# A change to a kernel

A Trainium2 kernel in raw Bass. Each change is traced through the code before it is run; then its result is given, and at the end why.

## The inputs

From the reference program:

~~~python
kernel_name = 'mk_hybrid_d4_jaxref_r8_f7e7f6'
~~~

The reference program's inputs, by name, type and shape:

~~~text
L0_attn_a_x: float32 [8, 256, 128]
L0_attn_a_ln1_w: float32 [6, 128]
L0_attn_a_ln1_b: float32 [6, 128]
L0_attn_a_wq: float32 [6, 128, 128]
L0_attn_a_wk: float32 [6, 128, 128]
L0_attn_a_wv: float32 [6, 128, 128]
L0_attn_a_wo: float32 [6, 128, 128]
L0_attn_a_bo: float32 [6, 128]
L0_attn_a_ln2_w: float32 [6, 128]
L0_attn_a_ln2_b: float32 [6, 128]
L0_attn_a_w1: float32 [6, 128, 512]
L0_attn_a_w2: float32 [6, 512, 128]
L0_attn_b_Wq: float32 [1, 128, 128]
L0_attn_b_Wk: float32 [1, 128, 128]
L0_attn_b_Wv: float32 [1, 128, 128]
L0_attn_b_Wg: float32 [128, 128]
L0_attn_b_Wo: float32 [128, 128]
L0_attn_b_gn_gamma: float32 [128]
L0_attn_b_gn_beta: float32 [128]
L0_ffn_wqkv: float32 [2, 128, 1536]
L0_ffn_q_scale: float32 [2, 64]
L0_ffn_k_scale: float32 [2, 64]
L0_ffn_wo: float32 [2, 512, 128]
L0_ffn_ln_g: float32 [2, 128]
L0_ffn_ln_b: float32 [2, 128]
L0_ffn_w1: float32 [2, 128, 682]
L0_ffn_b1: float32 [2, 682]
L0_ffn_w2: float32 [2, 341, 128]
L0_ffn_b2: float32 [2, 128]
L1_attn_a_ln1_g: float32 [128]
L1_attn_a_ln1_b: float32 [128]
L1_attn_a_ln2_g: float32 [128]
L1_attn_a_ln2_b: float32 [128]
L1_attn_a_rms_in_w: float32 [128]
L1_attn_a_Wq: float32 [128, 128]
L1_attn_a_Wk: float32 [128, 128]
L1_attn_a_Wv: float32 [128, 256]
L1_attn_a_conv_q_w: float32 [128, 4]
L1_attn_a_conv_k_w: float32 [128, 4]
L1_attn_a_conv_v_w: float32 [256, 4]
L1_attn_a_Wa: float32 [128, 4]
L1_attn_a_dt_bias: float32 [4]
L1_attn_a_A_log: float32 [4]
L1_attn_a_Wb: float32 [128, 4]
L1_attn_a_Wg: float32 [128, 256]
L1_attn_a_o_norm_w: float32 [64]
L1_attn_a_Wo: float32 [256, 128]
L1_attn_a_W2: float32 [128, 128]
L1_attn_a_b2: float32 [128]
L1_attn_b_w: float32 [128, 512]
L1_attn_b_u: float32 [128, 512]
L1_attn_b_bias: float32 [512]
L1_ffn_W: float32 [128, 128]
L1_ffn_b: float32 [128]
L1_ffn_lora_down: float32 [4, 100]
L1_ffn_lora_up: float32 [50, 4]
L1_ffn_down_aux: float32 [100, 128]
L1_ffn_up_aux: float32 [128, 50]
L2_attn_a_w_in: float32 [128, 256]
L2_attn_a_b_in: float32 [256]
L2_attn_a_w_gx: float32 [8, 32, 16]
L2_attn_a_b_gx: float32 [128]
L2_attn_a_w_ga: float32 [8, 32, 16]
L2_attn_a_b_ga: float32 [128]
L2_attn_a_a_real_param: float32 [128]
L2_attn_a_a_imag_param: float32 [128]
L2_attn_a_w_out: float32 [256, 128]
L2_attn_a_b_out: float32 [128]
L2_attn_b_W_qkv: float32 [384, 128]
L2_attn_b_b_qkv: float32 [384]
L2_ffn_W_r: float32 [128, 128]
L2_ffn_W_k: float32 [128, 128]
L2_ffn_W_v: float32 [128, 128]
L2_ffn_mu_r: float32 [128]
L2_ffn_mu_k: float32 [128]
L3_attn_a_in_proj_w: float32 [512, 128]
L3_attn_a_in_proj_b: float32 [512]
L3_attn_a_conv_w: float32 [256, 4]
L3_attn_a_conv_b: float32 [256]
L3_attn_a_A_log: float32 [16, 256]
L3_attn_a_D: float32 [256]
L3_attn_a_x_proj_w: float32 [96, 256]
L3_attn_a_dt_proj_w: float32 [256, 64]
L3_attn_a_dt_proj_b: float32 [256]
L3_attn_a_out_proj_w: float32 [128, 256]
L3_attn_a_out_proj_b: float32 [128]
L3_attn_b_W_q: float32 [128, 128]
L3_attn_b_W_k: float32 [128, 128]
L3_attn_b_W_v: float32 [128, 128]
L3_attn_b_W_o: float32 [128, 128]
L3_ffn_Wc: float32 [128, 32, 4]
L3_ffn_bc: float32 [32, 4]
L3_ffn_W1: float32 [32, 4, 128, 32]
L3_ffn_b1: float32 [32, 4, 32]
L3_ffn_W2: float32 [32, 4, 128, 32]
L3_ffn_b2: float32 [32, 4, 128]
~~~

## The kernel

This version passes the check below. Parts that the changes do not touch are left out, as marked.

~~~python
from contextlib import ExitStack
import numpy as np
import concourse.bass as bass
from concourse import mybir
F32 = mybir.dt.float32
ALU = mybir.AluOpType
ACT = mybir.ActivationFunctionType
AX = mybir.AxisListType.X
P = 128
SEQS = 8
LEN = 256
TOK = SEQS * LEN
W = 512
NJ = TOK // W
SPW = W // LEN
TPW = W // P
# ... lines 17 to 22 left out
    def signals(self, names, prefix=""):
        sems = [self.nc.alloc_semaphore(f"{self.name}_{prefix}{s}") for s in names.split()]
        self.sems += sems
        return sems
    def sb(self, name, shape):
        return self.stack.enter_context(self.nc.sbuf_tensor(f"{self.name}_{name}", shape, F32))
# ... lines 29 to 34 left out
def toks(j, w=W):
    return slice(j * w, (j + 1) * w)
class LayerNorm:
    def __init__(self, K, st, prefix, affine=False):
        self.K, self.affine = K, affine
# ... lines 40 to 42 left out
        self.xc, self.sq = K.ln_xc, K.ln_sq
    def pe(self, pe, k, src, wait_src, wait_var_bank=None):
        nc, K = self.K.nc, self.K
# ... lines 46 to 92 left out
    def __init__(self, K, st, groups, heads, dv, scale, prefix="att_", sim_banks=lambda g: 2 * (g % 2),
                 moved_banks=4, o_bank=lambda g: 6 + g % 2):
        self.K, self.groups, self.G, self.dv, self.scale = K, groups, heads, dv, scale
# ... lines 96 to 105 left out
        flat = self.K.ps[:, b:b + 2, :].rearrange("p b n -> p (b n)")
# ... lines 107 to 197 left out
def linear_attention_stage(K, depth=6):
    nc = K.nc
    HD, HEADS, CH = 16, 8, 4
    st = Stage(nc, "linattn")
# ... lines 202 to 205 left out
     st.x_done) = st.signals(
# ... lines 207 to 209 left out
    outer = LayerNorm(K, st, "outer_")
# ... lines 211 to 213 left out
    wq, wk, wv, wo = (wa[:, toks(i, P)] for i in range(4))
# ... lines 215 to 411 left out
def window_attention_stage(K, tag):
    nc = K.nc
    DEPTH, DH, GH, QC = 2, 64, 4, 4
    NB = 4
    LAG = 2
    HID = 341
    HC = [(0, 128), (128, 128), (256, HID - 256)]
    st = Stage(nc, f"window{tag}")
# ... lines 420 to 422 left out
     st.sh2_low, st.sh2_high, st.hid_a, st.hid_g, st.gelu_done, st.hid_done, st.mlp_ready, st.x_done) = st.signals(
# ... lines 424 to 427 left out
    outer = LayerNorm(K, st, "outer_")
# ... lines 429 to 438 left out
    wo = [wa[:, o + c * P:o + (c + 1) * P] for c in range(QC)]
# ... lines 440 to 462 left out
    seqs = lambda ap: ap.rearrange("p (s n) -> p s n", n=LEN)
# ... lines 464 to 484 left out
    v_bank = lambda n, t: (5, 6, 4, 5)[t] if n else (6, 7, 0, 1)[t]
# ... lines 486 to 815 left out
    st = Stage(nc, "retention")
# ... lines 817 to 819 left out
     st.out_ready, st.x_done) = st.signals(
# ... lines 821 to 823 left out
    outer = LayerNorm(K, st, "outer_")
    wt = st.sb("wt", [P, K.d["retention_w"].shape[1]])
    wq, wk, wv, wg, wo = (wt[:, toks(i, P)] for i in range(5))
# ... lines 827 to 940 left out
def gated_delta_stage(K):
    nc = K.nc
    H, KD, VD, CC, PAD = 4, 32, 64, 2, 3
# ... lines 944 to 946 left out
    st = Stage(nc, "delta")
# ... lines 948 to 958 left out
     st.w2_ready, st.gelu, st.x_sum, st.x_done) = st.signals(
# ... lines 960 to 967 left out
    outer = LayerNorm(K, st, "outer_")
    inner = LayerNorm(K, st, "inner_", affine=True)
    wt = st.sb("wt", [P, K.d["delta_w"].shape[1]])
# ... lines 971 to 973 left out
    wo = [wt[:, toks(6 + i, P)] for i in range(2)]
# ... lines 975 to 978 left out
    conv_w = [[wt[:, o + 4 * c + k:o + 4 * c + k + 1] for k in range(4)] for c in range(4)]
    o += 16
    ln1g, ln1b, ln2g, ln2b, rms_w, b2, onw = (wt[:, o + i:o + i + 1] for i in range(7))
    upto, after = ct[:, 0:P], ct[:, P:2 * P]
# ... lines 983 to 987 left out
    xi = [st.sb(f"xi{i}", [P, SEQS, LEN + PAD]) for i in range(2)]
# ... lines 989 to 1000 left out
    gam, nt, pt, xm, xt, ym = (st.sb(n, [P, 2, H, P]) for n in ("gam", "nt", "pt", "xm", "xt", "ym"))
# ... lines 1002 to 1005 left out
    seqs = lambda ap: ap.rearrange("p (s n) -> p s n", n=LEN)
# ... lines 1007 to 1011 left out
    with nc.Block() as block:
# ... lines 1013 to 1017 left out
        def _(pe):
# ... lines 1019 to 1081 left out
            with pe.Fori(0, SEQS) as b:
# ... lines 1083 to 1088 left out
                for u in range(2):
                    for a in range(2):
                        for i in range(H):
                            rows = slice(KD * i, KD * i + KD)
# ... lines 1093 to 1174 left out
        def _(act):
# ... lines 1176 to 1257 left out
            for c in range(CC):
                for j in range(NJ):
                    act.wait_ge(st.on_ready, at(c, j))
                    nc.scalar.activation((K.ln_xc, K.ln_sq)[c][:, toks(j)], K.ps[:, 4 * c + j, :], ACT.Ln,
                                         scale=1.0 / VD, bias=K.eps_rms).then_inc(st.on_log, 1)
# ... lines 1263 to 1449 left out
def lora_linear_stage(K, tag):
    nc = K.nc
    st = Stage(nc, f"lora{tag}")
    (st.w_ready, st.t1_ready, st.t1_copied, st.t2_ready, st.t2_copied, st.delta_ready,
     st.weff_ready, st.out_ready, st.x_done) = st.signals(
        "w_ready t1_ready t1_copied t2_ready t2_copied delta_ready weff_ready out_ready x_done")
    outer = LayerNorm(K, st, "outer_")
    wt = st.sb("wt", [P, K.d["lora_w"].shape[1]])
    w_t, down_t, down_aux, up_t, upaux_t, bias = (
# ... lines 1459 to 1504 left out
def lstm_stage(K):
    nc = K.nc
    st = Stage(nc, "lstm")
    (st.w_ready, st.gates_ready, st.gates_done, st.tanh_done, st.c_part, st.c_new, st.c_tanh,
     st.h_ready) = st.signals(
        "w_ready gates_ready gates_done tanh_done c_part c_new c_tanh h_ready")
    outer = LayerNorm(K, st, "outer_")
    wt = st.sb("wt", [P, K.d["lstm_w"].shape[1]])
    w = [wt[:, toks(g, P)] for g in range(4)]
    u = [wt[:, 512 + P * g:512 + P * (g + 1)] for g in range(4)]
    bias = [wt[:, 1024 + g:1025 + g] for g in range(4)]
# ... lines 1516 to 1519 left out
    hs = st.sb("hs", [P, SEQS, LEN])
# ... lines 1521 to 1581 left out
    st = Stage(nc, "lru")
# ... lines 1583 to 1586 left out
     st.rot_d, st.rotated, st.scanned, st.out_ready, st.x_done, st.hrot_done) = st.signals(
# ... lines 1588 to 1591 left out
    outer = LayerNorm(K, st, "outer_")
    wt = st.sb("wt", [P, K.d["lru_w"].shape[1]])
# ... lines 1594 to 1758 left out
def channel_mix_stage(K, tag):
    nc = K.nc
    st = Stage(nc, f"chmix{tag}")
    (st.w_ready, st.omm_ready, st.prev_ready, st.prev_edge, st.mixed, st.r_ready, st.r_gate,
     st.k_ready, st.k_relu, st.k_sq, st.v_ready, st.out_gated, st.x_done) = st.signals(
        "w_ready omm_ready prev_ready prev_edge mixed r_ready r_gate k_ready k_relu k_sq v_ready "
        "out_gated x_done")
    outer = LayerNorm(K, st, "outer_")
    wt = st.sb("wt", [P, K.d["chmix_w"].shape[1]])
# ... lines 1768 to 1775 left out
    with nc.Block() as block:
# ... lines 1777 to 1780 left out
        def _(pe):
# ... lines 1782 to 1789 left out
            for j in range(NJ):
                pe.wait_ge(st.k_sq, j + 1)
                nc.tensor.matmul(K.ps[:, 4 + j, :], wv, ka[:, toks(j)], start=True, stop=True).then_inc(st.v_ready, 1)
        @block.scalar
        def _(act):
# ... lines 1795 to 1797 left out
            for j in range(NJ):
                for i in range(2):
                    act.wait_ge(outer.norm_ready, at(0, j))
                    seqs = h[:, toks(j)].rearrange("p (s n) -> p s n", n=LEN)
# ... lines 1802 to 1815 left out
        def _(dve):
# ... lines 1817 to 1822 left out
            for j in range(NJ):
                dve.wait_ge(outer.norm_ready, at(0, j))
# ... lines 1825 to 1828 left out
            for j in range(NJ):
                dve.wait_ge(st.v_ready, j + 1)
# ... lines 1831 to 1833 left out
            for j in range(NJ):
                dve.wait_ge(st.out_gated, j + 1)
                nc.vector.tensor_tensor(K.x[:, toks(j)], K.x[:, toks(j)], r[:, toks(j)], ALU.add)\
                    .then_inc(st.x_done, 1)
# ... lines 1838 to 1842 left out
def causal_attention_stage(K):
    nc = K.nc
    st = Stage(nc, "causal")
    (st.w_ready, st.qk_ready, st.qk_done, st.v_ready, st.v_copied, st.o_turned, st.x_done) = st.signals(
        "w_ready qk_ready qk_done v_ready v_copied o_turned x_done")
    outer = LayerNorm(K, st, "outer_")
    wt = st.sb("wt", [P, K.d["causal_w"].shape[1]])
    wq, wk, wv = (wt[:, toks(i, P)] for i in range(3))
    bias = [wt[:, 384 + i:385 + i] for i in range(3)]
# ... lines 1852 to 1855 left out
    for s in range(SEQS):
        for t in range(2):
# ... lines 1858 to 1860 left out
            groups.append(([(q, k)], t + 1, K.causal[:, LEN * t:LEN * t + (t + 1) * P], v,
                           o[:, toks(2 * s + t, P)].unsqueeze(1)))
    att = Attention(K, st, groups, 1, P, float(P) ** -0.5)
    with nc.Block() as block:
# ... lines 1865 to 1868 left out
        def _(pe):
            outer.pe(pe, 0, K.x, lambda j: None)
            pe.wait_ge(st.w_ready, 16)
            for i, w in enumerate((wq, wk)):
                for j in range(NJ):
                    pe.wait_ge(outer.norm_ready, at(0, j))
                    nc.tensor.matmul(K.ps[:, 4 * i + j, :], w, K.h[:, toks(j)], start=True, stop=True)\
                        .then_inc(st.qk_ready, 1)
            for j in range(NJ):
# ... lines 1878 to 1881 left out
                mm.then_inc(st.v_ready, 1)
# ... lines 1883 to 1886 left out
            for j in range(NJ):
                for t in range(TPW):
                    mm = nc.tensor.transpose(K.ps[:, j, toks(t, P)], o[:, toks(TPW * j + t, P)], K.ident)
                mm.then_inc(st.o_turned, 1)
        @block.scalar
        def _(act):
# ... lines 1893 to 1895 left out
            for i in range(2):
                for j in range(NJ):
                    act.wait_ge(st.qk_ready, at(i, j))
                    nc.scalar.activation(qk[:, i, toks(j)], K.ps[:, 4 * i + j, :], ACT.Identity, bias=bias[i])\
                        .then_inc(st.qk_done, 1)
            for j in range(NJ):
                act.wait_ge(st.v_ready, j + 1)
                nc.scalar.activation(vt[:, toks(j)], K.ps[:, j, :], ACT.Copy).then_inc(st.v_copied, 1)
            att.act(act, 0)
        @block.vector
        def _(dve):
# ... lines 1907 to 1909 left out
            for j in range(NJ):
                dve.wait_ge(st.o_turned, j + 1)
                nc.vector.scalar_tensor_tensor(K.x[:, toks(j)], K.ps[:, j, :], bias[2], K.x[:, toks(j)],
                                               ALU.add, ALU.add).then_inc(st.x_done, 1)
    st.end()
# ... lines 1915 to 1936 stand in the diff
    wo = [wt[:, o + P * c:o + P * (c + 1)] for c in range(CC)]
    o += 256
    a_log = wt[:, o:o + CC * NS]
    o += CC * NS
    conv_w = [[wt[:, o + 4 * c + k:o + 4 * c + k + 1] for k in range(4)] for c in range(CC)]
    o += 8
    in_b = [wt[:, o + i:o + i + 1] for i in range(4)]
    conv_b, d_skip, dt_b = ([wt[:, o + 4 + 2 * i + c:o + 5 + 2 * i + c] for c in range(CC)] for i in range(3))
# ... lines 1945 to 1967 stand in the diff
            pe.wait_ge(st.w_ready, 16)
            pe.wait_ge(outer.log_ready, NJ)
            for j in range(NJ):
                pe.wait_ge(outer.norm_ready, at(0, j))
                for i in range(4):
                    b = 4 * (j % 2) + i
                    if j >= 2:
                        pe.wait_ge(st.x_in, 2 * (j - 1))
                        pe.wait_ge(st.z_done, 2 * (j - 1))
                    nc.tensor.matmul(K.ps[:, b, :], win[i], K.h[:, toks(j)], start=True, stop=True)\
# ... lines 1978 to 2011 stand in the diff
            nc.scalar.preload_act_table_set("natural_log_exp_and_others")
            outer.act(act, 0)
            act.wait_ge(st.w_ready, 16)
            nc.scalar.activation(flat(a2[:, 0]), a_log, ACT.Exp).then_inc(st.a_exp, 1)
            act.wait_ge(outer.norm_ready, NJ)
            for j in range(NJ):
                for c in range(CC):
# ... lines 2019 to 2091 stand in the diff
            dve.wait_ge(st.w_ready, 16)
            dve.wait_ge(st.a_exp, 1)
            nc.vector.tensor_scalar(flat(a2[:, 0]), flat(a2[:, 0]), -1.0, None, ALU.mult).then_inc(st.a_neg, 1)
            dve.wait_ge(st.a_neg, 1)
            nc.vector.tensor_scalar(flat(a2[:, 1]), flat(a2[:, 0]), -1e-6, None, ALU.is_gt).then_inc(st.a_tiny, 1)
            dve.wait_ge(st.a_tiny, 1)
            nc.vector.tensor_scalar(flat(a2[:, 2]), flat(a2[:, 1]), -1.0, 1.0, ALU.mult, ALU.add).then_inc(st.a_keep, 1)
            dve.wait_ge(st.a_keep, 1)
            nc.vector.tensor_tensor(flat(a2[:, 2]), flat(a2[:, 2]), flat(a2[:, 0]), ALU.mult).then_inc(st.a_keep, 1)
            dve.wait_ge(st.a_keep, 2)
            nc.vector.tensor_tensor(flat(a2[:, 2]), flat(a2[:, 2]), flat(a2[:, 1]), ALU.add).then_inc(st.a_safe, 1)
            dve.wait_ge(st.a_safe, 1)
            nc.vector.reciprocal(flat(a2[:, 2]), flat(a2[:, 2])).then_inc(st.a_inv, 1)
            dve.wait_ge(outer.norm_ready, NJ)
            for j in range(NJ):
                for c in range(CC):
# ... lines 2108 to 2182 stand in the diff
    nc = K.nc
    HEADS, DH, GH = 16, 8, 4
    ROUNDS = 2
    st = Stage(nc, "rope")
    (st.w_ready, st.lin_ready, st.rot_cos, st.rot_sin, st.rotated, st.v_ready, st.v_copied,
     st.q_copied, st.q_head, st.o_turned, st.o_moved, st.proj_ready, st.x_done, st.heads_read,
     st.first_kv) = st.signals(
        "w_ready lin_ready rot_cos rot_sin rotated v_ready v_copied q_copied q_head o_turned "
        "o_moved proj_ready x_done heads_read first_kv")
    outer = LayerNorm(K, st, "outer_")
    wt = st.sb("wt", [P, K.d["rope_w"].shape[1]])
    wqk = [[wt[:, toks(i, P)] for i in (0, 1)], [wt[:, toks(i, P)] for i in (2, 3)]]
    wv, wo = wt[:, 512:640], wt[:, 640:768]
# ... lines 2196 to 2215 left out
    with nc.Block() as block:
# ... lines 2217 to 2220 left out
        def _(pe):
            outer.pe(pe, 0, K.x, lambda j: None)
            pe.wait_ge(st.w_ready, 16)
            for i in range(2):
                for j in range(NJ):
                    pe.wait_ge(outer.norm_ready, at(0, j))
# ... lines 2227 to 2232 left out
            for j in range(NJ):
# ... lines 2234 to 2236 left out
                mm.then_inc(st.v_ready, 1)
# ... lines 2238 to 2252 left out
        def _(act):
            nc.scalar.preload_act_table_set("natural_log_exp_and_others")
            outer.act(act, 0)
            for j in range(NJ):
                act.wait_ge(st.v_ready, j + 1)
                nc.scalar.activation(vt[:, toks(j)], K.ps[:, 4 + j, :], ACT.Copy).then_inc(st.v_copied, 1)
# ... lines 2259 to 2265 left out
            for j in range(NJ):
                act.wait_ge(st.o_turned, j + 1)
                nc.scalar.activation(ot[:, toks(j)], K.ps[:, j, :], ACT.Copy).then_inc(st.o_moved, 1)
# ... lines 2269 to 2296 left out
        def _(dve):
            outer.dve(dve, 0, K.x, K.h)
            dve.wait_ge(st.w_ready, 16)
            for i in range(2):
                for j in range(NJ):
                    b = (NJ * i + j) % 2
                    n = NJ * i + j
                    seqs = lambda ap: ap.rearrange("p (s n) -> p s n", n=LEN)
# ... lines 2305 to 2327 left out
def switch_stage(K, tag):
# ... lines 2329 to 2334 left out
    st = Stage(nc, f"switch{tag}")
# ... lines 2336 to 2338 left out
     st.y_ready, st.x_done) = st.signals(
# ... lines 2340 to 2342 left out
    outer = LayerNorm(K, st, "outer_")
    wt = st.sb("wt", [P, K.d["switch_w"].shape[1]])
    w1 = st.sb("w1", [P, ES, GT])
    w2 = st.sb("w2", [P, NQ, P])
    wc, b2, b1, bc, tie = wt[:, 0:128], wt[:, 128:256], wt[:, 256:288], wt[:, 288:289], wt[:, 289:321]
# ... lines 2348 to 2357 left out
    with nc.Block() as block:
# ... lines 2359 to 2382 left out
        def _(pe):
# ... lines 2384 to 2397 left out
            for j in range(NJ):
# ... lines 2399 to 2402 left out
                for t in range(TPW):
                    for g in range(4):
                        rows, tile = slice(32 * g, 32 * g + 32), toks(TPW * j + t, P)
# ... lines 2406 to 2417 left out
            for c in range(4):
# ... lines 2419 to 2421 left out
                for q in range(8):
                    for r in range(4):
                        rows = slice(32 * r, 32 * r + 32)
# ... lines 2425 to 2506 left out
def build(nc, d, out):
    K = Kernel()
    K.nc, K.d = nc, d
    stored = nc.alloc_semaphore("output_stored")
    with ExitStack() as ctx:
        def sb(name, shape):
            return ctx.enter_context(nc.sbuf_tensor(name, shape, F32))
        K.ps = ctx.enter_context(nc.psum_tensor("ps", [P, 8, W], F32))
        K.x = sb("x", [P, TOK])
        K.y = sb("y", [P, TOK])
        K.h = sb("h", [P, TOK])
        K.ln_xc = sb("ln_xc", [P, TOK])
        K.ln_sq = sb("ln_sq", [P, TOK])
        consts = sb("consts", [P, d["consts"].shape[1]])
        K.mean_mat = consts[:, 0:128]
        K.ident = consts[:, 128:256]
        K.head_mask16 = consts[:, 256:384]
        K.half_ones = consts[:, 384:512]
        K.causal = consts[:, 512:1024]
        K.banded = consts[:, 1024:1536]
        K.gamma_row = consts[:, 1536:1792]
        K.gamma_col = consts[:, 1792:1794]
        K.eps_ln = consts[:, 1794:1795]
        K.eps_gn = consts[:, 1795:1796]
        K.eps_rms = consts[:, 1796:1797]
        K.ln_shift = consts[:, 1797:1798]
        K.one = consts[:, 1798:1799]
        st = Stage(nc, "load")
        (st.loaded, st.moved, st.copied) = st.signals(
            "loaded moved copied")
# ... lines 2537 to 2558 left out
        st = Stage(nc, "store")
        (st.moved, st.copied) = st.signals(
            "moved copied")
# ... lines 2562 to 2632 left out
def _xpos_tables():
    f32 = np.float32
    half = np.arange(0, 64, 2, dtype=f32)
# ... lines 2636 to 2639 left out
    scale = (base[None, :] ** ((t - f32(LEN // 2)) / f32(32))[:, None]).astype(f32)
    angle, scale = (np.tile(z, (1, 4)).T for z in (angle, scale))
# ... lines 2642 to 2660 left out
def _arrays(v):
# ... lines 2662 to 2670 left out
    half = np.arange(512) ^ 32
    a["window_tabs"] = _xpos_tables()
    layers, mlps = [], []
    for l in range(2):
        wqkv = g("wqkv")[l]
        cols = []
        for i in range(2):
            w = wqkv[:, 512 * i:512 * (i + 1)]
            for c in range(4):
                cols += [w[:, toks(c, P)], w[:, half][:, toks(c, P)]]
        cols += [wqkv[:, 1024:1536], _chunks(g("wo")[l])]
        for name in ("q_scale", "k_scale"):
            scale = np.tile(g(name)[l], 8)
            cols += [_columns(scale[:P]), _columns(scale[half][:P])]
# ... lines 2685 to 2694 left out
    rows = lambda w: np.broadcast_to(w[None, :], (P, len(w)))
    a["delta_w"] = np.concatenate([
        g("Wq"), g("Wk"), g("Wv"), g("Wg"), _chunks(g("Wo")), g("W2"), g("Wa"), g("Wb"), rows(g("dt_bias")),
        rows(g("A_log")), g("conv_q_w"), g("conv_k_w"), _chunks(g("conv_v_w")),
# ... lines 2699 to 2702 left out
    lora = np.zeros((P, 439), np.float32)
# ... lines 2704 to 2711 left out
    a["lstm_w"] = np.concatenate([g("w"), g("u"), _columns(g("bias"))], 1)
# ... lines 2713 to 2721 left out
    swap = np.arange(P) ^ 1
    a["rope_w"] = np.concatenate([g("W_q").T, g("W_q").T[:, swap], g("W_k").T, g("W_k").T[:, swap],
                                  g("W_v").T, g("W_o").T, _rope_tables()], 1)
    g = lambda n: v["L3_attn_a_" + n]
    a["mamba_w"] = np.concatenate([
# ... lines 2727 to 2732 stand in the diff
    a["switch_w"] = np.concatenate([g("Wc").reshape(P, P), g("b2").reshape(P, P), b1, _columns(g("bc").reshape(P)), tie],
                                   1)
    a["switch_w1"] = g("W1").transpose(2, 0, 1, 3).reshape(P, -1)
    a["switch_w2"] = g("W2").reshape(32, 4, P, 32).transpose(1, 3, 0, 2).reshape(P, -1)
    return {n: np.ascontiguousarray(x) for n, x in a.items()}
def kernel(**inputs):
# ... lines 2739 to 2742 left out
    d = {n: nc.dram_tensor(f"in_{n}", a.shape, mybir.dt.from_np(a.dtype), kind="ExternalInput").ap()
         for n, a in arrays.items()}
    out = nc.dram_tensor("out", (SEQS, LEN, P), F32, kind="ExternalOutput").ap()
    build(nc, d, out)
    r = _run(nc, [{f"in_{n}": a for n, a in arrays.items()}], core_ids=[0])
    return r.results[0]["out"]
~~~

## The check

Each version is built for the chip and then run in the instruction-level simulator with its race detector on. The run must end, and the outputs must be finite and agree with the reference within bounds. A version can fail by a data race, a semaphore race, a deadlock, NaN or inf, wrong values, a read of memory that it has not written, or a refusal by the build. The simulator fills memory that was never written with NaN and refuses most reads of bytes that still belong to an earlier tile.

## Change 1, to the kernel above

~~~diff
--- before.py
+++ after.py
@@ -1915,22 +1915,32 @@
 def mamba_stage(K):
     nc = K.nc
     NS, DTR, CC, PAD = 16, 64, 2, 3
+    HALVES, HT, SH = 2, TOK // 2, SEQS // 2
+    TH = HT // P
+    STEPS = HALVES * NS * CC
+    LAG = 3
     st = Stage(nc, "mamba")
-    (st.w_ready, st.in_ready, st.x_in, st.edge, st.z_done, st.conv, st.conved, st.silu_done,
-     st.xdbl_ready, st.xdbl_copied, st.dt_ready, st.dt_biased, st.dt_abs, st.dt_exp, st.sp_w,
-     st.sp_rest, st.sp_most, st.sp_log, st.dt_done, st.a_exp, st.a_neg, st.a_tiny, st.a_keep,
-     st.a_safe, st.a_inv, st.picked, st.bc_ready, st.abar_done, st.less_one, st.bx_done, st.bx1_done, st.b_used, st.cut,
-     st.scanned, st.c_used, st.summed, st.y_d, st.y_gated, st.out_ready, st.x_done, st.zeroed) = st.signals(
-        "w_ready in_ready x_in edge z_done conv conved silu_done xdbl_ready xdbl_copied dt_ready "
-        "dt_biased dt_abs dt_exp sp_w sp_rest sp_most sp_log dt_done a_exp a_neg a_tiny a_keep a_safe "
-        "a_inv picked bc_ready abar_done less_one bx_done bx1_done b_used cut scanned c_used summed y_d y_gated "
-        "out_ready x_done zeroed")
+    (st.w_ready, st.step_ready, st.in_ready, st.x_in, st.edge, st.z_done, st.conv, st.conved, st.silu_done,
+     st.xdbl_ready, st.xd_copied, st.c_copied, st.cb_done, st.xt_turned, st.xt_copied, st.b_turned, st.b_copied,
+     st.dt_ready, st.dt_biased, st.dt_abs, st.dt_exp, st.sp_w, st.sp_rest, st.sp_most, st.sp_log, st.dt_done,
+     st.a_exp, st.a_neg, st.a_tiny, st.a_keep, st.a_safe, st.a_inv, st.inv_turned, st.inv_copied, st.diag_done,
+     st.skip_ready, st.skip_done, st.c_stored, st.c_loaded0, st.c_loaded1, st.c_loaded2, st.c_loaded3,
+     st.m_ready, st.a_ready, st.v_ready, st.scanned, st.cg_ready, st.y_added, st.y_skip, st.y_gated, st.out_ready,
+     st.x_done) = st.signals(
+        "w_ready step_ready in_ready x_in edge z_done conv conved silu_done xdbl_ready xd_copied c_copied cb_done "
+        "xt_turned xt_copied b_turned b_copied dt_ready dt_biased dt_abs dt_exp sp_w sp_rest sp_most sp_log dt_done "
+        "a_exp a_neg a_tiny a_keep a_safe a_inv inv_turned inv_copied diag_done skip_ready skip_done c_stored "
+        "c_loaded0 c_loaded1 c_loaded2 c_loaded3 m_ready a_ready v_ready scanned cg_ready y_added y_skip y_gated "
+        "out_ready x_done")
+    c_loaded = [st.c_loaded0, st.c_loaded1, st.c_loaded2, st.c_loaded3]
     outer = LayerNorm(K, st, "outer_")
     wt = st.sb("wt", [P, K.d["mamba_w"].shape[1]])
+    step = st.sb("step", [P, P + 1])
     o = 0
     win = [wt[:, toks(i, P)] for i in range(4)]
     o += 512
-    wx = [wt[:, o + 96 * c:o + 96 * (c + 1)] for c in range(CC)]
+    wx = [wt[:, o + 96 * c:o + 96 * c + DTR + NS] for c in range(CC)]
+    wc = [wt[:, o + 96 * c + DTR + NS:o + 96 * (c + 1)] for c in range(CC)]
     o += 192
     wdt = [wt[0:DTR, o + P * c:o + P * (c + 1)] for c in range(CC)]
     o += 256
@@ -1945,23 +1955,48 @@
     out_b = wt[:, o + 10:o + 11]
     xi = st.sb("xi", [P, CC, SEQS, LEN + PAD])
     xc = st.sb("xc", [P, CC, TOK])
-    xd = st.sb("xd", [96, TOK])
+    xt = st.sb("xt", [P, 2 * TH, CC * P])
+    xd = st.sb("xd", [DTR + NS, TOK])
     dt = st.sb("dt", [P, CC, TOK])
     ab = st.sb("ab", [P, CC, TOK])
     bx = st.sb("bx", [P, CC, TOK])
-    yy = st.sb("yy", [P, CC, TOK])
     a2 = st.sb("a2", [P, 3, CC, NS])
-    acol = st.sb("acol", [P, 2, 2, CC])
-    selb = st.sb("selb", [96, 2, 2, P])
+    inv_t = st.sb("inv_t", [DTR + NS, CC * P])
+    diag = st.sb("diag", [P, CC * NS, P])
+    b_tm = st.sb("b_tm", [P, 2 * TH, NS])
+    m = st.sb("m", [P, 2, TH, P + 1])
+    cd = m.rearrange("p n t w -> p (n t w)")
+    cb = K.ln_sq
+    skip = [xi[:, c].rearrange("p s n -> p (s n)") for c in range(CC)]
+    cbr = st.sb("cbr", [P, 4, HT])
     z = [K.y, st.sb("z1", [P, TOK])]
-    ab1 = st.sb("ab1", [P, TOK])
-    hs = [[K.ln_xc, K.ln_sq], [K.h, st.sb("h1", [P, TOK])]]
+    rows = slice(DTR, DTR + NS)
     flat = lambda ap: ap.rearrange("p c n -> p (c n)")
     seqs = lambda ap: ap.rearrange("p (s n) -> p s n", n=LEN)
+    half = lambda H: slice(H * HT, (H + 1) * HT)
+    a_buf = lambda k: ab[:, (k % 4) // 2, toks(k % 2, HT)]
+    g_buf = lambda k: bx[:, (k % 4) // 2, toks(k % 2, HT)]
+    cg_buf = lambda k: (K.h, K.ln_xc)[(k % 4) // 2][:, toks(k % 2, HT)]
+    v_bank = lambda k: 4 + 2 * (k % 2)
+    y_bank = lambda c: 2 * c
+    dram_c = nc.dram_tensor("mamba_c", (NS, TOK), F32, kind="Internal").ap()
+    parts = [(k // (NS * CC), (k // CC) % NS, k % CC) for k in range(STEPS)]
     with nc.Block() as block:
         @block.sync
         def _(sp):
             sp.dma_start(wt[:, :], K.d["mamba_w"]).then_inc(st.w_ready, 16)
+            sp.dma_start(step[:, :], K.d["mamba_step"]).then_inc(st.step_ready, 16)
+            for H in range(HALVES):
+                sp.wait_ge(st.c_copied, 2 * (H + 1))
+                sp.dma_start(dram_c[:, half(H)], cd[rows, half(H)]).then_inc(st.c_stored, 16)
+            for n in range(HALVES * NS):
+                H, s = n // NS, n % NS
+                if s == 0:
+                    sp.wait_ge(st.c_stored, 16 * (H + 1))
+                if n >= 4:
+                    sp.wait_ge(st.cg_ready, CC * (n - 3))
+                sp.dma_start(cbr[:, n % 4, :], dram_c[s:s + 1, half(H)].partition_broadcast(P))\
+                    .then_inc(c_loaded[n % 4], 16)
         @block.tensor
         def _(pe):
             outer.pe(pe, 0, K.x, lambda j: None)
@@ -1978,34 +2013,86 @@
                         .then_inc(st.in_ready, 1)
             pe.wait_ge(st.x_in, 2 * NJ)
             pe.wait_ge(st.z_done, 2 * NJ)
-            pe.wait_ge(st.silu_done, 2)
-            for j in range(NJ):
+            pe.wait_ge(st.a_inv, 1)
+            for c in range(CC):
+                mm = nc.tensor.transpose(K.ps[0:NS, 7, toks(c, P)], a2[:, 2, c, :], K.ident)
+            mm.then_inc(st.inv_turned, 1)
+            for H in range(HALVES):
+                pe.wait_ge(st.silu_done, CC * (H + 1))
+                if H:
+                    pe.wait_ge(st.dt_biased, 2 * CC * H)
+                for j in range(2 * H, 2 * H + 2):
+                    for c in range(CC):
+                        nc.tensor.matmul(K.ps[0:DTR + NS, j % 2, :], wx[c], xc[:, c, toks(j)],
+                                         start=(c == 0), stop=(c == 1))
+                    for c in range(CC):
+                        mm = nc.tensor.matmul(K.ps[rows, 2 + j % 2, :], wc[c], xc[:, c, toks(j)],
+                                              start=(c == 0), stop=(c == 1))
+                    mm.then_inc(st.xdbl_ready, 1)
+                pe.wait_ge(st.inv_copied, 1)
+                if H:
+                    pe.wait_ge(st.skip_done, CC * H)
+                for i in range(4):
+                    for t in range(2):
+                        for c in range(CC):
+                            mm = nc.tensor.transpose(K.ps[:, 4 + i, toks(CC * t + c, P)],
+                                                     xc[:, c, toks(TH * H + 2 * i + t, P)], K.ident)
+                    mm.then_inc(st.xt_turned, 1)
+                for j in range(2 * H, 2 * H + 2):
+                    pe.wait_ge(st.xd_copied, j + 1)
+                    pe.wait_ge(st.cb_done, j + 1)
+                    pe.wait_ge(st.c_copied, j + 1)
+                pe.wait_ge(st.xt_copied, 4 * H + 1)
+                for t in range(TH):
+                    mm = nc.tensor.transpose(K.ps[:, 4, toks(t, NS)], xd[rows, toks(TH * H + t, P)],
+                                             K.ident[rows, rows])
+                mm.then_inc(st.b_turned, 1)
+                for j in range(2 * H, 2 * H + 2):
+                    for c in range(CC):
+                        nc.tensor.matmul(K.ps[:, 2 * (j % 2) + c, :], wdt[c], xd[0:DTR, toks(j)], start=True, stop=True)\
+                            .then_inc(st.dt_ready, 1)
+                pe.wait_ge(st.xt_copied, 4 * H + 4)
                 for c in range(CC):
-                    mm = nc.tensor.matmul(K.ps[0:96, j, :], wx[c], xc[:, c, toks(j)], start=(c == 0), stop=(c == 1))
-                mm.then_inc(st.xdbl_ready, 1)
-            for j in range(NJ):
-                pe.wait_ge(st.xdbl_copied, j + 1)
+                    if c:
+                        pe.wait_ge(st.b_copied, H + 1)
+                    for w in range(2):
+                        mm = nc.tensor.matmul(K.ps[:, (6, 4)[c] + w, :], inv_t[rows, toks(c, P)],
+                                              cb[rows, toks(2 * H + w)], start=True, stop=True)
+                    mm.then_inc(st.skip_ready, 1)
+            pe.wait_ge(st.dt_biased, 2 * CC * HALVES)
+            pe.wait_ge(st.skip_done, CC * HALVES)
+            pe.wait_ge(st.diag_done, 1)
+            for k in range(STEPS + LAG):
+                if k < STEPS:
+                    H, s, c = parts[k]
+                    pe.wait_ge(st.m_ready, k // CC + 1)
+                    if k >= 2:
+                        pe.wait_ge(st.scanned, k - 1)
+                    for q in range(SH):
+                        out = K.ps[:, v_bank(k) + q // 2, :]
+                        at0 = LEN * (q % 2)
+                        nc.tensor.matmul(out[:, at0:at0 + P + 1], xt[:, TH * H + 2 * q, toks(c, P)],
+                                         m[:, (k // CC) % 2, 2 * q, :], start=(q % 2 == 0), stop=False,
+                                         skip_group_check=True)
+                        mm = nc.tensor.matmul(out[:, at0 + P:at0 + LEN], xt[:, TH * H + 2 * q + 1, toks(c, P)],
+                                              m[:, (k // CC) % 2, 2 * q + 1, 0:P], start=False, stop=True,
+                                              skip_group_check=True)
+                    mm.then_inc(st.v_ready, 1)
+                if k >= LAG:
+                    i = k - LAG
+                    H, s, c = parts[i]
+                    pe.wait_ge(st.cg_ready, i + 1)
+                    if H and s == 0:
+                        pe.wait_ge(st.y_skip, c + 1)
+                    for w in range(2):
+                        mm = nc.tensor.matmul(K.ps[:, y_bank(c) + w, :], diag[:, c * NS + s, :],
+                                              cg_buf(i)[:, toks(w)], start=(s == 0), stop=(s == NS - 1),
+                                              skip_group_check=True)
+                    mm.then_inc(st.y_added, 1)
+            for j in range(NJ):
+                pe.wait_ge(st.y_gated, CC * (j // 2 + 1))
                 for c in range(CC):
-                    b = 4 + (2 * j + c) % 4
-                    if j >= 2:
-                        pe.wait_ge(st.dt_biased, 2 * j + c - 3)
-                    nc.tensor.matmul(K.ps[:, b, :], wdt[c], xd[0:DTR, toks(j)], start=True, stop=True)\
-                        .then_inc(st.dt_ready, 1)
-            pe.wait_ge(st.dt_biased, 2 * NJ)
-            with pe.Fori(0, NS // 2) as m:
-                for u in range(2):
-                    k = m * 2 + u
-                    pe.wait_ge(st.picked, k + 1)
-                    for i in range(2):
-                        pe.wait_ge((st.b_used, st.c_used)[i], k * CC + CC)
-                        for j in range(NJ):
-                            mm = nc.tensor.matmul(K.ps[:, 4 * i + j, :], selb[:, u, i, :], xd[:, toks(j)],
-                                                  start=True, stop=True)
-                        mm.then_inc(st.bc_ready, 1)
-            for j in range(NJ):
-                pe.wait_ge(st.y_gated, CC)
-                for c in range(CC):
-                    mm = nc.tensor.matmul(K.ps[:, j, :], wo[c], yy[:, c, toks(j)], start=(c == 0), stop=(c == 1))
+                    mm = nc.tensor.matmul(K.ps[:, 4 + j, :], wo[c], dt[:, c, toks(j)], start=(c == 0), stop=(c == 1))
                 mm.then_inc(st.out_ready, 1)
         @block.scalar
         def _(act):
@@ -2019,73 +2106,72 @@
                     act.wait_ge(st.in_ready, 4 * j + 3 + c)
                     nc.scalar.activation(z[c][:, toks(j)], K.ps[:, 4 * (j % 2) + 2 + c, :], ACT.Silu,
                                          bias=in_b[2 + c]).then_inc(st.z_done, 1)
-            for c in range(CC):
-                act.wait_ge(st.conved, c + 1)
-                nc.scalar.activation(xc[:, c, :], xc[:, c, :], ACT.Silu).then_inc(st.silu_done, 1)
-            for j in range(NJ):
-                act.wait_ge(st.xdbl_ready, j + 1)
-                nc.scalar.activation(xd[:, toks(j)], K.ps[0:96, j, :], ACT.Copy).then_inc(st.xdbl_copied, 1)
-            for j in range(NJ):
+            act.wait_ge(st.inv_turned, 1)
+            nc.scalar.activation(inv_t[rows, :], K.ps[0:NS, 7, 0:CC * P], ACT.Copy).then_inc(st.inv_copied, 1)
+            for H in range(HALVES):
                 for c in range(CC):
-                    act.wait_ge(st.dt_ready, 2 * j + c + 1)
-                    nc.scalar.activation(dt[:, c, toks(j)], K.ps[:, 4 + (2 * j + c) % 4, :], ACT.Identity,
-                                         bias=dt_b[c]).then_inc(st.dt_biased, 1)
+                    act.wait_ge(st.conved, CC * H + c + 1)
+                    nc.scalar.activation(xc[:, c, half(H)], xc[:, c, half(H)], ACT.Silu).then_inc(st.silu_done, 1)
+            for H in range(HALVES):
+                for j in range(2 * H, 2 * H + 2):
+                    act.wait_ge(st.xdbl_ready, j + 1)
+                    nc.scalar.activation(xd[:, toks(j)], K.ps[0:DTR + NS, j % 2, :], ACT.Copy).then_inc(st.xd_copied, 1)
+                for j in range(2 * H, 2 * H + 2):
+                    for c in range(CC):
+                        act.wait_ge(st.dt_ready, CC * j + c + 1)
+                        nc.scalar.activation(dt[:, c, toks(j)], K.ps[:, 2 * (j % 2) + c, :], ACT.Identity,
+                                             bias=dt_b[c]).then_inc(st.dt_biased, 1)
             nc.scalar.preload_act_table_set("natural_log_exp_and_others")
-            act.wait_ge(st.dt_biased, 2 * NJ)
-            for c in range(CC):
-                nc.scalar.activation(ab[:, c, :], dt[:, c, :], ACT.Abs).then_inc(st.dt_abs, 1)
-                act.wait_ge(st.dt_abs, c + 1)
-                nc.scalar.activation(ab[:, c, :], ab[:, c, :], ACT.Exp, scale=-1.0).then_inc(st.dt_exp, 1)
-            for c in range(CC):
-                act.wait_ge(st.sp_rest, c + 1)
-                nc.scalar.activation(bx[:, c, :], bx[:, c, :], ACT.Ln).then_inc(st.sp_log, 1)
-            act.wait_ge(st.dt_done, CC)
-            with act.Fori(0, NS // 2) as m:
-                for u in range(2):
-                    k = m * 2 + u
-                    for c in range(CC):
-                        act.wait_ge(st.picked, k + 1)
-                        act.wait_ge(st.scanned, k * CC + c + 1)
-                        nc.scalar.activation(ab[:, c, :], dt[:, c, :], ACT.Exp, scale=acol[:, u, 0, c:c + 1])\
-                            .then_inc(st.abar_done, 1)
-                    act.wait_ge(st.abar_done, k * CC + CC)
-                    act.wait_ge(st.bx1_done, k + 1)
-                    nc.scalar.activation(ab1[:, :], ab[:, 1, :], ACT.Copy, bias=-1.0).then_inc(st.less_one, 1)
+            for H in range(HALVES):
+                act.wait_ge(st.dt_biased, 2 * CC * (H + 1))
+                for c in range(CC):
+                    n = CC * H + c
+                    nc.scalar.activation(ab[:, c, half(H)], dt[:, c, half(H)], ACT.Abs).then_inc(st.dt_abs, 1)
+                    act.wait_ge(st.dt_abs, n + 1)
+                    nc.scalar.activation(ab[:, c, half(H)], ab[:, c, half(H)], ACT.Exp, scale=-1.0).then_inc(st.dt_exp, 1)
+                for c in range(CC):
+                    n = CC * H + c
+                    act.wait_ge(st.sp_rest, n + 1)
+                    nc.scalar.activation(bx[:, c, half(H)], bx[:, c, half(H)], ACT.Ln).then_inc(st.sp_log, 1)
+            act.wait_ge(st.step_ready, 16)
+            act.wait_ge(st.c_stored, 16 * HALVES)
+            act.wait_ge(st.b_copied, HALVES)
+            act.wait_ge(st.dt_done, CC * HALVES)
+            def build(n):
+                H, s = n // NS, n % NS
+                if n >= 2:
+                    act.wait_ge(st.v_ready, CC * (n - 1))
+                for t in range(TH):
+                    w = P + 1 - t % 2
+                    a = nc.scalar.activation(m[:, n % 2, t, 0:w], step[:, 0:w], ACT.Copy,
+                                             scale=b_tm[:, TH * H + t, s:s + 1])
+                a.then_inc(st.m_ready, 1)
+            build(0)
+            for n in range(HALVES * NS):
+                for c in range(CC):
+                    k = CC * n + c
+                    H, s = n // NS, n % NS
+                    if k >= 4:
+                        act.wait_ge(st.scanned, k - 3)
+                    nc.scalar.activation(a_buf(k), dt[:, c, half(H)], ACT.Exp, scale=a2[:, 0, c, s:s + 1])\
+                        .then_inc(st.a_ready, 1)
+                if n + 1 < HALVES * NS:
+                    build(n + 1)
         @block.gpsimd
         def _(pool):
             nc.gpsimd.memset(xi[:, :, :, 0:PAD], 0.0).then_inc(st.edge, 1)
             pool.wait_ge(st.a_inv, 1)
-            pool.wait_ge(st.dt_done, CC)
-            pool.wait_ge(st.zeroed, 1)
-            def pick(k, u):
-                for i in range(2):
-                    nc.gpsimd.tensor_copy(selb[:, u, i, :],
-                                          K.ident[0:96, bass.ds(k + (DTR + NS * i), 1)].to_broadcast([96, P]))
-                    p = nc.gpsimd.tensor_copy(acol[:, u, i, :].unsqueeze(2), a2[:, 2 * i, :, bass.ds(k, 1)])
-                p.then_inc(st.picked, 1)
-            def grow(k):
-                pool.wait_ge(st.less_one, k + 1)
-                pool.wait_ge(st.b_used, k * CC + (CC + 1))
-                nc.gpsimd.tensor_tensor(bx[:, 1, :], bx[:, 1, :], ab1[:, :], ALU.mult).then_inc(st.bx1_done, 1)
-            def add_to_y(k, u):
-                for c in range(CC):
-                    pool.wait_ge(st.c_used, k * CC + CC + (c + 1))
-                    pool.wait_ge(st.summed, k * CC + CC + (c + 1))
-                    nc.gpsimd.tensor_tensor(yy[:, c, :], yy[:, c, :], hs[u][c][:, :], ALU.add).then_inc(st.summed, 1)
-            pool.sem_inc(st.bx1_done, 1)
-            pick(0, 0)
-            pick(1, 1)
-            grow(0)
-            with pool.Fori(0, NS // 2 - 1) as m:
-                for u in range(2):
-                    k = m * 2 + (u + 1)
-                    pool.wait_ge(st.c_used, k * CC + CC)
-                    pick(k + 1, u)
-                    grow(k)
-                    add_to_y(m * 2 + u, u)
-            grow(NS - 1)
-            add_to_y(NS - 2, 0)
-            add_to_y(NS - 1, 1)
+            nc.gpsimd.tensor_tensor(diag[:, :, :], K.ident.unsqueeze(1).to_broadcast([P, CC * NS, P]),
+                                    flat(a2[:, 2]).unsqueeze(2).to_broadcast([P, CC * NS, P]), ALU.mult)\
+                .then_inc(st.diag_done, 1)
+            pool.wait_ge(outer.norm_ready, NJ)
+            pool.wait_ge(st.in_ready, 4 * NJ)
+            for k in range(STEPS):
+                pool.wait_ge(c_loaded[(k // CC) % 4], 16 * (k // CC // 4 + 1))
+                pool.wait_ge(st.scanned, k + 1)
+                if k >= 4:
+                    pool.wait_ge(st.y_added, k - 3)
+                nc.gpsimd.tensor_tensor(cg_buf(k), g_buf(k), cbr[:, (k // CC) % 4, :], ALU.mult).then_inc(st.cg_ready, 1)
         @block.vector
         def _(dve):
             outer.dve(dve, 0, K.x, K.h)
@@ -2108,75 +2194,86 @@
                     dve.wait_ge(st.in_ready, 4 * j + c + 1)
                     nc.vector.tensor_scalar(xi[:, c, SPW * j:SPW * (j + 1), PAD:], seqs(K.ps[:, 4 * (j % 2) + c, :]),
                                             in_b[c], None, ALU.add).then_inc(st.x_in, 1)
-            dve.wait_ge(st.x_in, 2 * NJ)
             dve.wait_ge(st.edge, 1)
+            for H in range(HALVES):
+                dve.wait_ge(st.x_in, 4 * (H + 1))
+                own = slice(SH * H, SH * (H + 1))
+                for c in range(CC):
+                    nc.vector.tensor_scalar(seqs(xc[:, c, half(H)]), xi[:, c, own, 3:3 + LEN], conv_w[c][3], conv_b[c],
+                                            ALU.mult, ALU.add).then_inc(st.conv, 1)
+                for k in (2, 1, 0):
+                    for c in range(CC):
+                        dve.wait_ge(st.conv, 6 * H + 2 * (3 - k) + c - 1)
+                        v = nc.vector.scalar_tensor_tensor(seqs(xc[:, c, half(H)]), xi[:, c, own, k:k + LEN],
+                                                           conv_w[c][k], seqs(xc[:, c, half(H)]), ALU.mult, ALU.add)
+                        v.then_inc(st.conved if k == 0 else st.conv, 1)
+            for H in range(HALVES):
+                for j in range(2 * H, 2 * H + 2):
+                    dve.wait_ge(st.xdbl_ready, j + 1)
+                    nc.vector.tensor_copy(cd[rows, toks(j)], K.ps[rows, 2 + j % 2, :]).then_inc(st.c_copied, 1)
+                    dve.wait_ge(st.xd_copied, j + 1)
+                    nc.vector.tensor_tensor(cb[rows, toks(j)], K.ps[rows, 2 + j % 2, :], xd[rows, toks(j)], ALU.mult)\
+                        .then_inc(st.cb_done, 1)
+                for i in range(4):
+                    dve.wait_ge(st.xt_turned, 4 * H + i + 1)
+                    nc.vector.tensor_copy(xt[:, TH * H + 2 * i:TH * H + 2 * i + 2, :].rearrange("p t d -> p (t d)"),
+                                          K.ps[:, 4 + i, :]).then_inc(st.xt_copied, 1)
+                dve.wait_ge(st.b_turned, H + 1)
+                nc.vector.tensor_copy(b_tm[:, TH * H:TH * (H + 1), :].rearrange("p t n -> p (t n)"),
+                                      K.ps[:, 4, 0:TH * NS]).then_inc(st.b_copied, 1)
+                for c in range(CC):
+                    dve.wait_ge(st.skip_ready, CC * H + c + 1)
+                    b = (6, 4)[c]
+                    nc.vector.scalar_tensor_tensor(skip[c][:, half(H)], K.ps[:, b:b + 2, :].rearrange("p b n -> p (b n)"),
+                                                   d_skip[c], xc[:, c, half(H)], ALU.subtract, ALU.mult)\
+                        .then_inc(st.skip_done, 1)
+            for H in range(HALVES):
+                for c in range(CC):
+                    n = CC * H + c
+                    dve.wait_ge(st.dt_exp, n + 1)
+                    nc.vector.tensor_scalar(bx[:, c, half(H)], ab[:, c, half(H)], 1.0, None, ALU.add).then_inc(st.sp_w, 1)
+                    dve.wait_ge(st.sp_w, n + 1)
+                    nc.vector.scalar_tensor_tensor(ab[:, c, half(H)], bx[:, c, half(H)], 1.0, ab[:, c, half(H)],
+                                                   ALU.subtract, ALU.subtract).then_inc(st.sp_rest, 1)
+                for c in range(CC):
+                    n = CC * H + c
+                    dve.wait_ge(st.sp_rest, n + 1)
+                    nc.vector.scalar_tensor_tensor(dt[:, c, half(H)], dt[:, c, half(H)], 0.0, ab[:, c, half(H)],
+                                                   ALU.max, ALU.subtract).then_inc(st.sp_most, 1)
+                for c in range(CC):
+                    n = CC * H + c
+                    dve.wait_ge(st.sp_most, n + 1)
+                    dve.wait_ge(st.sp_log, n + 1)
+                    nc.vector.tensor_tensor(dt[:, c, half(H)], dt[:, c, half(H)], bx[:, c, half(H)], ALU.add)\
+                        .then_inc(st.dt_done, 1)
+            def finish(H, c):
+                dve.wait_ge(st.y_added, CC * NS * H + CC * (NS - 1) + c + 1)
+                b = y_bank(c)
+                nc.vector.tensor_tensor(dt[:, c, half(H)], K.ps[:, b:b + 2, :].rearrange("p b n -> p (b n)"),
+                                        skip[c][:, half(H)], ALU.subtract).then_inc(st.y_skip, 1)
+                dve.wait_ge(st.y_skip, CC * H + c + 1)
+                nc.vector.tensor_tensor(dt[:, c, half(H)], dt[:, c, half(H)], z[c][:, half(H)], ALU.mult)\
+                    .then_inc(st.y_gated, 1)
+            dve.wait_ge(st.sp_log, CC * HALVES)
+            dve.wait_ge(st.z_done, CC * NJ)
+            for k in range(STEPS):
+                dve.wait_ge(st.v_ready, k + 1)
+                dve.wait_ge(st.a_ready, k + 1)
+                if k >= 4:
+                    dve.wait_ge(st.cg_ready, k - 3)
+                for q in range(SH):
+                    at0 = LEN * (q % 2)
+                    g = nc.vector.tensor_tensor_scan(g_buf(k)[:, LEN * q:LEN * (q + 1)],
+                                                     K.ps[:, v_bank(k) + q // 2, at0:at0 + LEN],
+                                                     a_buf(k)[:, LEN * q:LEN * (q + 1)], 0.0, ALU.add, ALU.mult)
+                g.then_inc(st.scanned, 1)
+                if k >= NS * CC + 2 and k < NS * CC + 2 + CC:
+                    finish(0, k - NS * CC - 2)
             for c in range(CC):
-                nc.vector.tensor_scalar(seqs(xc[:, c, :]), xi[:, c, :, 3:3 + LEN], conv_w[c][3], conv_b[c],
-                                        ALU.mult, ALU.add).then_inc(st.conv, 1)
-            for k in (2, 1, 0):
-                for c in range(CC):
-                    dve.wait_ge(st.conv, 2 * (3 - k) + c - 1)
-                    v = nc.vector.scalar_tensor_tensor(seqs(xc[:, c, :]), xi[:, c, :, k:k + LEN], conv_w[c][k],
-                                                       seqs(xc[:, c, :]), ALU.mult, ALU.add)
-                    v.then_inc(st.conved if k == 0 else st.conv, 1)
-            for c in range(CC):
-                dve.wait_ge(st.dt_exp, c + 1)
-                nc.vector.tensor_scalar(bx[:, c, :], ab[:, c, :], 1.0, None, ALU.add).then_inc(st.sp_w, 1)
-                dve.wait_ge(st.sp_w, c + 1)
-                nc.vector.scalar_tensor_tensor(ab[:, c, :], bx[:, c, :], 1.0, ab[:, c, :],
-                                               ALU.subtract, ALU.subtract).then_inc(st.sp_rest, 1)
-            for c in range(CC):
-                dve.wait_ge(st.sp_rest, c + 1)
-                nc.vector.scalar_tensor_tensor(dt[:, c, :], dt[:, c, :], 0.0, ab[:, c, :],
-                                               ALU.max, ALU.subtract).then_inc(st.sp_most, 1)
-            for c in range(CC):
-                dve.wait_ge(st.sp_most, c + 1)
-                dve.wait_ge(st.sp_log, c + 1)
-                nc.vector.tensor_tensor(dt[:, c, :], dt[:, c, :], bx[:, c, :], ALU.add).then_inc(st.dt_done, 1)
-            dve.wait_ge(st.dt_done, CC)
-            for c in range(CC):
-                nc.vector.tensor_scalar(yy[:, c, :], xc[:, c, :], d_skip[c], None, ALU.mult).then_inc(st.scanned, 1)
-            dve.wait_ge(st.scanned, CC)
-            dve.sem_inc(st.zeroed, 1)
-            dve.sem_inc(st.b_used, CC)
-            dve.sem_inc(st.c_used, CC)
-            dve.sem_inc(st.summed, 2 * CC)
-            with dve.Fori(0, NS // 2) as m:
-                for u in range(2):
-                    k = m * 2 + u
-                    for c in (1, 0):
-                        dve.wait_ge(st.bc_ready, k * 2 + 1)
-                        dve.wait_ge(st.picked, k + 1)
-                        nc.vector.scalar_tensor_tensor(bx[:, c, :], K.ps[:, 0:4, :].rearrange("p b n -> p (b n)"),
-                                                       acol[:, u, 1, c:c + 1], xc[:, c, :], ALU.mult, ALU.mult)\
-                            .then_inc(st.b_used, 1)
-                    dve.wait_ge(st.b_used, k * CC + 2 * CC)
-                    dve.wait_ge(st.abar_done, k * CC + 1)
-                    nc.vector.scalar_tensor_tensor(bx[:, 0, :], ab[:, 0, :], 1.0, bx[:, 0, :],
-                                                   ALU.subtract, ALU.mult).then_inc(st.bx_done, 1)
-                    dve.wait_ge(st.bx_done, k + 1)
-                    nc.vector.memset(seqs(ab[:, 0, :])[:, :, 0:1], 0.0).then_inc(st.cut, 1)
-                    dve.wait_ge(st.less_one, k + 1)
-                    nc.vector.memset(seqs(ab[:, 1, :])[:, :, 0:1], 0.0).then_inc(st.cut, 1)
-                    for c in range(CC):
-                        h = hs[u][c]
-                        dve.wait_ge(st.cut, k * CC + (c + 1))
-                        dve.wait_ge(st.summed, k * CC + (c + 1))
-                        if c == 1:
-                            dve.wait_ge(st.bx1_done, k + 2)
-                        nc.vector.tensor_tensor_scan(h[:, :], ab[:, c, :], bx[:, c, :], 0.0, ALU.mult, ALU.add)\
-                            .then_inc(st.scanned, 1)
-                        dve.wait_ge(st.bc_ready, k * 2 + 2)
-                        dve.wait_ge(st.scanned, k * CC + CC + (c + 1))
-                        nc.vector.tensor_tensor(h[:, :], h[:, :], K.ps[:, 4:8, :].rearrange("p b n -> p (b n)"),
-                                                ALU.mult).then_inc(st.c_used, 1)
-            for c in range(CC):
-                dve.wait_ge(st.summed, CC * NS + 2 * CC)
-                dve.wait_ge(st.z_done, CC * NJ)
-                nc.vector.tensor_tensor(yy[:, c, :], yy[:, c, :], z[c][:, :], ALU.mult).then_inc(st.y_gated, 1)
+                finish(1, c)
             for j in range(NJ):
                 dve.wait_ge(st.out_ready, j + 1)
-                nc.vector.scalar_tensor_tensor(K.x[:, toks(j)], K.ps[:, j, :], out_b, K.x[:, toks(j)],
+                nc.vector.scalar_tensor_tensor(K.x[:, toks(j)], K.ps[:, 4 + j, :], out_b, K.x[:, toks(j)],
                                                ALU.add, ALU.add).then_inc(st.x_done, 1)
     st.end()
 def rope_attention_stage(K):
@@ -2727,6 +2824,10 @@
         g("in_proj_w").T, _chunks(g("x_proj_w").T), _pad_rows(g("dt_proj_w").T, P), _chunks(g("out_proj_w").T),
         _chunks(g("A_log").T), _chunks(g("conv_w")),
         _columns(g("in_proj_b"), g("conv_b"), g("D"), g("dt_proj_b"), g("out_proj_b"))], 1)
+    step = np.zeros((P, P + 1), np.float32)
+    step[np.arange(P), np.arange(P)] = 1.0
+    step[np.arange(P), np.arange(P) + 1] = -1.0
+    a["mamba_step"] = step
     g = lambda n: v["L3_ffn_" + n]
     b1 = g("b1").reshape(32, 4, 32).transpose(1, 2, 0).reshape(P, 32)
     tie = np.broadcast_to(np.linspace(0.0, 1e-6, 32, dtype=np.float32), (P, 32))
~~~

### Trace

1. Hunks in order.
   - Hunk 1, head of `mamba_stage`: new constants (HALVES 2, HT 1024, SH 4, TH 8, STEPS 64, LAG 3), new semaphores, a `step` tile, and `wx` cut to 80 columns with `wc` holding the other 16.
   - Hunk 2, buffers and SP: `xt`, `inv_t`, `diag`, `b_tm`, `m`, `cbr`; `cd` aliases `m`, `cb` aliases `K.ln_sq`, `skip` aliases `xi`; a DRAM tensor `mamba_c` with two stores and 32 broadcast loads.
   - Hunk 3, PE: transposes, projections by halves, `v` matmuls in banks 4-7, `y` sums in banks 0-3, output in `K.ps[:, 4 + j, :]`.
   - Hunk 4, ACT and Pool: softplus by halves, `build`, exponentials, the `diag` product and the `cg` products.
   - Hunk 5, DVE: conv by halves, copies, `skip`, softplus, scans, `finish`.
   - Hunk 6, host: the `mamba_step` array, [128, 129].

2. Space, in bytes per partition. Globals are 5 × 8192 = 40960, and consts at least 7196. `wt` has 1267 columns, 5068; `step` 516; `xi` 16576; `xc` 16384; `xt` 16384; `xd` 8192; `dt`, `ab` and `bx` 49152; `a2` 384; `inv_t` 1024; `diag` 16384; `b_tm` 1024; `m` 8256; `cbr` 16384; `z1` 8192. The sum is 212076. The Trainium skill gives about 208 KiB usable on trn2, 212992. Rounding rows to 32 bytes adds 52. The visible total fits by under 1 KiB; hidden allocations cannot be counted.

3. Algebra. The old recurrence is h = a·h + (a−1)u. With g = h + u it becomes g_t = a(g_{t−1} + u_t − u_{t−1}), which `tensor_tensor_scan(..., 0.0, ALU.add, ALU.mult)` on PSUM differences and `a_buf` computes. The inverse of A moves into `diag`. `skip` holds (ΣCB·inv − D)·x and is subtracted, so D·x comes back with a plus sign. Values agree.

4. The `v` matmuls and written-bits. For q = 0 the first matmul writes columns 0-128 with start True, clearing the bank's bits. The second writes columns 128-255: column 128 accumulates −u_127, and the others have clear bits and are overwritten. For q = 1, columns 256-384 are written with start False on clear bits, then 384-511. Could q = 1 add to stale data? `start=(q % 2 == 0)` cleared the whole bank first, and the Trainium skill's zero region is the full 2 KiB bank, so the new columns overwrite.

5. PSUM hand-offs in the half loop. `wx` uses banks 0 and 1, `wc` uses 2 and 3 at partitions 64-79. The dt matmuls reuse banks 0-3 after `xd_copied`, `cb_done` and `c_copied` reach j+1. Half 1 waits `dt_biased` 4. Bank 7 is freed by `inv_copied`; bank 4 for the B transposes by `xt_copied` 4H+1; banks 6 and 7 for `skip` by 4H+4; banks 4 and 5 by `b_copied`. The transposes of half 1 wait `skip_done` 2. Each reader is counted out.

6. Main loop, first trips. PE v(0) needs `m_ready` 1, v(2) needs `scanned` 1, so banks 4 and 5 are free. `build(2)` needs `v_ready` 2, the last reader of slot 0. Exp k = 4 needs `scanned` 1; scan 4 needs `cg_ready` 1; Pool k = 4 needs `y_added` 1, produced at PE k = 3 after `cg_ready` 1. No cycle appears.

7. Half boundary. PE k = 34 yields `y_added` 32. At PE k = 35, v(35) is issued before the wait `y_skip` 1. DVE k = 34 scans, then `finish(0, 0)` waits `y_added` 31, already produced at PE k = 33. `finish(0, 1)` waits 32. Thus y for i = 32 proceeds after banks 0 and 1 are read. `finish` overwrites `dt` half 0 only after exponentials 0-31, covered by `a_ready` 35.
   At the end, `finish(1, c)` waits `y_added` 63 and 64. PE's i = 63 waits `cg_ready` 64, which follows `scanned` 64, so output banks 4-7 are free.

8. Aliases. `skip` half 0 writes flat columns 0-1023 of `xi`; conv of half 1 reads from 1036 on. `cd` fills 2048 of the 2064 columns of `m`; `build` waits `c_stored` 32. `cg_buf` uses `K.h` and `K.ln_xc` after `in_ready` 16 and `norm_ready` 4. Nothing unwritten is read.

9. The `cbr` ring. Load n waits `cg_ready` 2(n−3), meaning both products of n−4 are complete, which also consumed the previous load on the same `c_loaded[n % 4]`. One DMA is in flight per such semaphore, so 16·(n//4 + 1) identifies its load.

10. `c_stored` is different. The SP loop issues, for H = 0 and H = 1, `sp.wait_ge(st.c_copied, 2 * (H + 1))` and then a store with `.then_inc(st.c_stored, 16)`. Both stores are issued before the first load loop reaches `sp.wait_ge(st.c_stored, 16 * (H + 1))`, which at n = 0 asks for 16. Is store 0 complete before store 1 is issued?
    - Store 1 waits only `c_copied` 4. That comes from DVE copies of j = 2 and 3, which follow `xdbl_ready` 4, `silu_done` 4 and `dt_biased` 4.
    - No engine on that path waits for `c_stored`; its only other wait is ACT's 32, after softplus.
    So two DMAs on one semaphore may be in flight together.

11. Does the shared SP queue order them? The Trainium skill's DMA page says completion is not FIFO per issuing engine, and that two in-flight DMAs sharing one semaphore let a wait pass on a mix of increments. A value of 16 can therefore be met partly or wholly by store 1. The loads of `dram_c[s:s + 1, half(0)]` would then read rows that store 0 has not landed. ACT's 32 and the n = 16 wait of 32 are exact totals and sound; only the 16 is ambiguous.

12. Remaining operands. `inv_t[rows, :]` is an ACT write at partition 64 from PSUM partition 0, 32-aligned. `K.ident[rows, rows]` starts at 64 with `xd[rows]`, matching. `partition_broadcast(P)` on a [1, 1024] slice depends on builder shape rules that are not printed.

13. Weighing. Arithmetic, banks, rings and wait counts close. The one open place is the `c_stored` wait for 16 with both stores outstanding, a semaphore race whatever the actual timing; the stale DRAM read is its consequence. The forecast is a semaphore race, tempered because the stores are issued well apart and a checker that orders DMAs of one queue would let it through.

Verdict before the run: it fails with a semaphore race (chance of passing: 36 in 100).

### Result

The version failed with a semaphore race.

~~~text
SemaphoreRace: SP (I-11345) waits for semaphore $138 mamba_c_stored >= 16, which can be met by SP (I-11341) (incremented it to 16) and also by SP (I-11343) (incremented it to 32): on hardware the wait may pass after either.
~~~

## Trying a fix

Steps 10 and 11 found it: SP's wait `mamba_c_stored >= 16` can be met by I-11341, store 0 (to 16), or by I-11343, store 1 (to 32). A repair must order store 1 after store 0's increment; one wait before the second store does so without another semaphore.

~~~diff
--- before.py
+++ after.py
@@ -1989,4 +1989,6 @@
             for H in range(HALVES):
                 sp.wait_ge(st.c_copied, 2 * (H + 1))
+                if H:
+                    sp.wait_ge(st.c_stored, 16 * H)
                 sp.dma_start(dram_c[:, half(H)], cd[rows, half(H)]).then_inc(st.c_stored, 16)
             for n in range(HALVES * NS):
~~~

Store 1 is now issued only after all 16 counts of store 0. The later wait for 16 still follows both issues, but store 1's increment comes after the one it counts, which is safe. Store 0 needs only `c_copied` 2, so no cycle arises, and no space or semaphore is added. The risk is a second fault hidden behind the first, in the long scan pipeline or the half boundary; the counts there close on recount, so a pass is likely. Chance of passing: 82 in 100.

The patched version passed the check.

The run confirms that the patch cures the race: the first load's wait for 16 now follows a wait that only store 0 can meet. It was not run on a chip. The patch gives up any overlap of the two stores, an order that their disjoint halves of `dram_c` do not need. A semaphore for each store would also cure the race and would keep that overlap, so the try's "must order store 1 after store 0's increment" was too strong. The forecast's fear of a hidden second fault did not come true.

## Why change 1 failed

The Trainium skill's DMA page states the deciding rule: two DMAs in flight on one semaphore can fill a count together. Before the change these lines had no DRAM round trip; C reached PSUM through matmuls with `selb`.

The race could give wrong values on a chip (not run): eight SDMA engines done with both stores and eight with neither also make 16, so the first loads could read rows not yet landed.

The trace in hindsight. The forecast was right. Steps 10 and 11 decided it.

One overstatement, in step 11: "partly or wholly by store 1". With 16 rows on each side, the DMA page's rule gives 16 engines, and each engine's increment lands after its earlier writes. So store 0's increment on an engine precedes store 1's there, and a value of 16 can come only partly from store 1. The finding stands.

The other numbers recount: 212076 bytes, `y_added` 31 and 32, 1036, 2064.

Steps 2 and 12 left hidden allocations and `partition_broadcast` open; the patched version, which changes neither, settles both for the build.

To carry over. When several DMAs on a single semaphore can be in flight together, check whether an intermediate multiple of 16 can be reached by a mix of them. The full total, one semaphore per outstanding DMA, or a wait for the earlier DMA's full increment before the next DMA is issued identifies what has landed.
